# A change to a kernel

A Trainium2 kernel in raw Bass. Each change is traced through the code before it is run; then its result is given, and at the end why.

## The reference

~~~python
import numpy as np
import jax
import jax.numpy as jnp
def _softmax(x, axis=-1):
    return jax.nn.softmax(x, axis=axis)
def _gelu(x):
    return jax.nn.gelu(x, approximate=True)
def _silu(x):
    return jax.nn.silu(x)
def _sigmoid(x):
    return jax.nn.sigmoid(x)
def _layernorm(x, axis=-1, eps=1e-05):
    m = jnp.mean(x, axis=axis, keepdims=True)
    v = jnp.var(x, axis=axis, keepdims=True)
    return (x - m) / jnp.sqrt(v + eps)
def _scatter_add(tgt, idx, src, axis=0):
    return tgt.at[idx].add(src)
def _segment_sum(src, seg, n):
    return jax.ops.segment_sum(src, seg, n)
kernel_name = 'mk_cond_resid_d2_seqx_r4_64bf8c'
def setup_inputs(seed: int=0):
    np.random.seed(seed)
    _w = jnp.asarray
    def _rec_inputs():
        import jax
        import jax.numpy as jnp
        _rk = jax.random.key(seed)
        x = -0.0003929 + 0.9999 * jax.random.normal(jax.random.fold_in(_rk, 1), (16, 256, 512), jnp.float32)
        _lenS = 256 - jax.random.randint(jax.random.fold_in(_rk, 7), (16,), 0, max(1, 256 // 4) + 1, jnp.int32)
        _lenS2 = 256 - jax.random.randint(jax.random.fold_in(_rk, 8), (16,), 0, max(1, 256 // 4) + 1, jnp.int32)
        cond_2048 = 0.00782532 + 1.00527 * jax.random.normal(jax.random.fold_in(_rk, 11), (16, 512), jnp.float32)
        return (x, cond_2048)
    x, cond_2048 = _rec_inputs()
    def _L0_cond_setup():
        import jax, jax.numpy as jnp
        import numpy as np
        HEADS = 16
        EPS = 1e-06
        def _rms_norm(x, g):
            xf = x.astype(jnp.float32)
            y = xf * jax.lax.rsqrt(jnp.mean(xf * xf, axis=-1, keepdims=True) + EPS)
            return y.astype(x.dtype) * g
        key = jax.random.key(seed)
        ks = jax.random.split(key, 6)
        b, n, dim, emb_dim = (4, 512, 512, 512)
        d_head = dim // HEADS
        return {'x': jax.random.normal(ks[0], (b, n, dim), jnp.float32), 'emb': jax.random.normal(ks[1], (b, 1, emb_dim), jnp.float32), 'W_emb': jax.random.normal(ks[2], (emb_dim, 2 * dim), jnp.float32) * emb_dim ** (-0.5), 'b_emb': jnp.zeros((2 * dim,), jnp.float32), 'g_norm': jnp.ones((dim,), jnp.float32), 'W_qkv': jax.random.normal(ks[3], (dim, 3 * dim), jnp.float32) * dim ** (-0.5), 'g_q': jnp.ones((d_head,), jnp.float32), 'g_k': jnp.ones((d_head,), jnp.float32), 'W_out': jax.random.normal(ks[4], (dim, dim), jnp.float32) * dim ** (-0.5)}
    _L0_cond_all = _L0_cond_setup()
    _L0_cond_in = {k: v for k, v in _L0_cond_all.items() if k in ('W_emb', 'b_emb', 'g_norm', 'W_qkv', 'g_q', 'g_k', 'W_out')}
    del _L0_cond_all
    def _L1_cond_setup():
        import jax, jax.numpy as jnp
        import numpy as np
        B, T, D = (16, 128, 512)
        key = jax.random.key(seed)
        k0, k1, k2, k3 = jax.random.split(key, 4)
        scale = 1.0 / np.sqrt(D)
        return {'initial_state': jax.random.normal(k0, (B, D), jnp.float32), 'inputs': jax.random.normal(k1, (B, T, D), jnp.float32), 'W_ih': jax.random.normal(k2, (D, 3 * D), jnp.float32) * scale, 'W_hh': jax.random.normal(k3, (D, 3 * D), jnp.float32) * scale, 'b_ih': jnp.zeros((3 * D,), jnp.float32), 'b_hh': jnp.zeros((3 * D,), jnp.float32)}
    _L1_cond_all = _L1_cond_setup()
    _L1_cond_in = {k: v for k, v in _L1_cond_all.items() if k in ('W_ih', 'W_hh', 'b_ih', 'b_hh')}
    del _L1_cond_all
    return {'x': x, 'cond_2048': cond_2048, 'L0_cond_W_emb': _L0_cond_in['W_emb'], 'L0_cond_b_emb': _L0_cond_in['b_emb'], 'L0_cond_g_norm': _L0_cond_in['g_norm'], 'L0_cond_W_qkv': _L0_cond_in['W_qkv'], 'L0_cond_g_q': _L0_cond_in['g_q'], 'L0_cond_g_k': _L0_cond_in['g_k'], 'L0_cond_W_out': _L0_cond_in['W_out'], 'L1_cond_W_ih': _L1_cond_in['W_ih'], 'L1_cond_W_hh': _L1_cond_in['W_hh'], 'L1_cond_b_ih': _L1_cond_in['b_ih'], 'L1_cond_b_hh': _L1_cond_in['b_hh']}
def reference(x, cond_2048, L0_cond_W_emb, L0_cond_b_emb, L0_cond_g_norm, L0_cond_W_qkv, L0_cond_g_q, L0_cond_g_k, L0_cond_W_out, L1_cond_W_ih, L1_cond_W_hh, L1_cond_b_ih, L1_cond_b_hh):
    import jax
    import jax.numpy as jnp
    def _L0_cond_ref(x, emb, W_emb, b_emb, g_norm, W_qkv, g_q, g_k, W_out):
        import jax, jax.numpy as jnp
        import numpy as np
        HEADS = 16
        EPS = 1e-06
        def _rms_norm(x, g):
            xf = x.astype(jnp.float32)
            y = xf * jax.lax.rsqrt(jnp.mean(xf * xf, axis=-1, keepdims=True) + EPS)
            return y.astype(x.dtype) * g
        b, n, dim = x.shape
        h = HEADS
        d = dim // h
        scale_shift = emb @ W_emb + b_emb
        scale, shift = jnp.split(scale_shift, 2, axis=-1)
        xn = _rms_norm(x, g_norm) * (1.0 + scale) + shift
        qkv = xn @ W_qkv
        qkv = qkv.reshape(b, n, 3, h, d)
        q, k, v = jnp.moveaxis(qkv, 2, 0)
        q = jnp.swapaxes(q, 1, 2)
        k = jnp.swapaxes(k, 1, 2)
        v = jnp.swapaxes(v, 1, 2)
        q = _rms_norm(q, g_q)
        k = _rms_norm(k, g_k)
        logits = jnp.einsum('bhqd,bhkd->bhqk', q, k) * d ** (-0.5)
        attn = jax.nn.softmax(logits, axis=-1)
        o = jnp.einsum('bhqk,bhkd->bhqd', attn, v)
        o = jnp.swapaxes(o, 1, 2).reshape(b, n, dim)
        return o + o @ W_out
    def _L1_cond_ref(initial_state, inputs, W_ih, W_hh, b_ih, b_hh):
        import jax, jax.numpy as jnp
        import numpy as np
        B, T, D = (16, 128, 512)
        def cell(h, x):
            gi = x @ W_ih + b_ih
            gh = h @ W_hh + b_hh
            i_r, i_z, i_n = jnp.split(gi, 3, axis=-1)
            h_r, h_z, h_n = jnp.split(gh, 3, axis=-1)
            r = jax.nn.sigmoid(i_r + h_r)
            z = jax.nn.sigmoid(i_z + h_z)
            n = jnp.tanh(i_n + r * h_n)
            h_new = (1.0 - z) * n + z * h
            return (h_new, h_new)
        xs = jnp.swapaxes(inputs, 0, 1)
        _, hs = jax.lax.scan(cell, initial_state, xs)
        return jnp.swapaxes(hs, 0, 1)
    x = x + _L0_cond_ref(x, cond_2048[:, None, :], L0_cond_W_emb, L0_cond_b_emb, L0_cond_g_norm, L0_cond_W_qkv, L0_cond_g_q, L0_cond_g_k, L0_cond_W_out)
    x = x + _L1_cond_ref(cond_2048, x, L1_cond_W_ih, L1_cond_W_hh, L1_cond_b_ih, L1_cond_b_hh)
    return x
_drawn_inputs = setup_inputs
def setup_inputs(seed=0):
    import zlib
    import numpy as np
    out = dict(_drawn_inputs(seed))
    spreads = {'L0_cond_b_emb': (0.0, 0.1),
     'L0_cond_g_norm': (1.0, 0.2),
     'L0_cond_g_q': (1.0, 0.6),
     'L0_cond_g_k': (1.0, 0.6),
     'L1_cond_b_ih': (0.0, 0.311),
     'L1_cond_b_hh': (0.0, 0.499)}
    factors = {}
    for name, (base, spread) in spreads.items():
        noise = np.random.default_rng([zlib.crc32(name.encode()), seed]).standard_normal(out[name].shape)
        drawn = base * np.exp(spread * noise) if base else spread * noise
        out[name] = jnp.asarray(drawn.astype(out[name].dtype))
    for name, factor in factors.items():
        out[name] = (out[name] * factor).astype(out[name].dtype)
    return out
~~~

## The kernel

This version passes the check below. Parts that the changes do not touch are left out, as marked.

~~~python
from contextlib import ExitStack
import concourse.bass as bass
from concourse import mybir
F32 = mybir.dt.float32
F32R = mybir.dt.float32r
BF16 = mybir.dt.bfloat16
ALU = mybir.AluOpType
ACT = mybir.ActivationFunctionType
AXX = mybir.AxisListType.X
NB = 16
T = 256
D = 512
NH = 16
DH = 32
KC = 4
ST = 8
NT = T // ST
EPS = 1e-6
ADDR = 16512
class Sem:
    def __init__(self, handle):
        self.h = handle
        self.n = 0
    def up(self, k):
        self.n += k
        return (self, self.n)
class Queues:
    def __init__(self):
        self.q = {}
    def put(self, engine, fn, waits, sem, k):
        tok = sem.up(k) if sem is not None else None
        self.q.setdefault(engine, []).append((list(waits), fn, sem, k))
        return tok
    def emit(self, engine, eng):
        reached = {}
        for waits, fn, sem, k in self.q.get(engine, []):
            for tok in waits:
                if tok is None:
                    continue
                s, v = tok
                if reached.get(id(s), 0) < v:
                    eng.wait_ge(s.h, v)
                    reached[id(s)] = v
            ins = fn(eng)
            if sem is not None:
                ins.then_inc(sem.h, k)
def cond_resid_kernel(nc, x, cond, W_emb, b_emb, g_norm, W_qkv, g_q, g_k, W_out, W_ih, W_hh, b_ih, b_hh, out):
    gscr = nc.dram_tensor("gscr", [NT, 128, 3 * D], F32, kind="Internal").ap()
    xscr = nc.dram_tensor("xscr", [NB, T, D], F32, kind="Internal").ap()
    with ExitStack() as ctx:
        def sem(name):
            return Sem(ctx.enter_context(nc.semaphore(name)))
        Q = Queues()
        def pe(fn, *waits, inc=None):
            return Q.put("pe", fn, waits, inc, 1)
        def dve(fn, *waits, inc=None):
            return Q.put("dve", fn, waits, inc, 1)
        def act(fn, *waits, inc=None):
            return Q.put("act", fn, waits, inc, 1)
        before = [None]
        def pool(fn, *waits, inc):
            before[0] = Q.put("pool", fn, [before[0], *waits], inc, 1)
            return before[0]
        def dma(dst, src, *waits, inc):
            return Q.put("sp", lambda e: e.dma_start(dst, src), waits, inc, 16)
        arena = ctx.enter_context(nc.sbuf_tensor("arena", [128, 207 * 1024 // 4], F32))
        base = [ADDR]
        def sb(name, shape, dt=F32):
            n = 2 if dt == BF16 else 4
            for k in shape[1:]:
                n *= k
            h = nc.alloc_sbuf_tensor_at(name, shape, dt, offset=base[0])
            base[0] += (n + 31) // 32 * 32
            assert base[0] <= ADDR + 207 * 1024, name
            return h[:]
        ident = sb("ident", [128, 128])
# ... lines 77 to 95 left out
        bias = sb("bias", [128, 3 * D])
# ... lines 97 to 100 left out
        st = [(sb(f"kst{e}", [128, 4, 2, KC, 128], F32R), sb(f"qst{e}", [128, 4, 2, KC, 128], F32R)) for e in range(2)]
# ... lines 102 to 107 left out
        xl = sb("xl", [128, KC, T], F32R)
# ... lines 109 to 114 left out
        x1s = sb("x1s", [128, 2, D])
        V = sb("V", [128, 2, 2, D])
        sq = sb("sq", [128, 2, D])
        P = sb("P", [128, 2, 4, T])
        PT = sb("PT", [128, 4, 2, 128])
        base[0] = a_st
        wemb = sb("wemb", [128, KC, 2 * D])
        wstage = sb("wstage", [128, KC, 3 * D])
        cnat = sb("cnat", [NB, D])
        vnat = sb("vnat", [14, 128])
        assert base[0] <= a_kh
        base[0] = a_w
        whh = sb("whh", [128, KC, 3 * D])
        wih = sb("wih", [128, KC, 3 * D])
        assert base[0] <= a_st
        GI = sb("GI", [128, 2, ST, 4, 128])
        assert base[0] <= a_st + 2 * 16384
        base[0] = a_kh
        nat = sb("nat", [128, 2, 3 * D])
        x1T = sb("x1T", [128, 2, KC, 128])
        assert base[0] <= a_xf
        x1n = sb("x1n", [128, 2, D])
        assert base[0] <= a_xh
        outG = sb("outG", [128, 2, ST, 128])
        assert base[0] <= a_xb
        hG = sb("hG", [128, 2, 128])
        hT = sb("hT", [128, 128])
        bhn = sb("bhn", [128, 128])
        v_r, v_u, v_v, v_w, v_n, v_az, v_z, v_d = (sb(f"v{k}", [128, 128]) for k in range(8))
        assert base[0] <= a_xb + 8192
        bhh = outG.rearrange("p e s f -> p (e s f)")[:, 0:3 * D]
        ps = ctx.enter_context(nc.psum_tensor("ps", [128, 8, 512], F32))
        pS = [ps[:, 2 * e:2 * e + 2, :].rearrange("p a (j t) -> p (a j) t", t=T) for e in range(2)]
        pP = ps[:, 4:6, :].rearrange("p a (j k t) -> p (a j) k t", j=2, k=2)
        pO = [ps[:, 6, 128 * e:128 * e + 128] for e in range(2)]
        pR = [ps[:, 6, 256 + 128 * e:384 + 128 * e] for e in range(2)]
        pM = ps[:, 7, :]
        (s_lc, s_lwe, s_lw, s_lwo, s_x, s_xr, s_id, s_cT, s_cTs, s_ss, s_aff, s_ws, s_wi, s_ssx, s_rx, s_xs, s_xT, s_xn,
         s_xh, s_xlo, s_qkv, s_raw, s_sq, s_red, s_rq, s_nrm, s_qT, s_qTs, s_kTs, s_kst, s_qst, s_v, s_S, s_mx, s_ex, s_ri,
         s_rb, s_P, s_pa, s_pd, s_rT, s_pv, s_o, s_op, s_x1) = (
            sem(n) for n in ("s_lc s_lwe s_lw s_lwo s_x s_xr s_id s_cT s_cTs s_ss s_aff s_ws s_wi s_ssx s_rx s_xs s_xT s_xn "
                             "s_xh s_xlo s_qkv s_raw s_sq s_red s_rq s_nrm s_qT s_qTs s_kTs s_kst s_qst s_v s_S s_mx s_ex s_ri "
                             "s_rb s_P s_pa s_pd s_rT s_pv s_o s_op s_x1").split())
        s_xo = [sem("s_xo0"), sem("s_xo1")]
        xtok = {}
        def x_load(b):
            xtok["x"] = dma(xb, x[b].rearrange("(i p) d -> p i d", p=128), xtok.get("xT"), inc=s_x)
        x_load(0)
        dma(cnat, cond, inc=s_lc)
        dma(vnat[0:8, :], b_emb.rearrange("(c p) -> c p", p=128), inc=s_lc)
        dma(vnat[8:12, :], g_norm.rearrange("(c p) -> c p", p=128), inc=s_lc)
        for j in range(4):
            dma(vnat[12:13, 32 * j:32 * j + 32], g_q.rearrange("(o p) -> o p", o=1), inc=s_lc)
            t_cs = dma(vnat[13:14, 32 * j:32 * j + 32], g_k.rearrange("(o p) -> o p", o=1), inc=s_lc)
        t_we = dma(wemb, W_emb.rearrange("(c p) n -> p c n", p=128), inc=s_lwe)
# ... lines 170 to 176 left out
        def x_square(b):
            for i in range(2):
                r = sqn[0] % 2
                sqn[0] += 1
                xtok["ssx"] = act(lambda e, i=i, r=r: e.activation(sq[:, r, :], xb[:, i, :], ACT.Square,
                                                                   accum_out=ssx[:, i:i + 1]),
                                  xtok["x"], sqfree.get(r), xtok.get("rx"), inc=s_ssx)
                sqfree[r] = xtok["ssx"]
            t = pool(lambda e: e.tensor_scalar(msx, ssx, 1.0 / D, EPS, ALU.mult, ALU.add),
                     xtok["ssx"], xtok.get("rx"), inc=s_rx)
            xtok["rx"] = pool(lambda e: e.tensor_tensor(rx, msx, mh[:, 0:2], ALU.pow),
                              t, t_mh, xtok.get("xs"), inc=s_rx)
        def x_scale(b):
            for i in range(2):
                xtok["xs"] = dve(lambda e, i=i: e.tensor_scalar(xb[:, i, :], xb[:, i, :], rx[:, i:i + 1], None, ALU.mult),
                                 xtok["rx"], inc=s_xs)
        misc = {"free": []}
        def x_transpose(b, half):
            v = pM.rearrange("p (c t) -> p c t", c=2)
            waits = [xtok["xs"], t_id, *misc["free"]]
            for k in range(2):
                for i in range(2):
                    c = 2 * half + k
                    last = k == 1 and i == 1
                    tok = pe(lambda e, k=k, i=i, c=c: e.transpose(v[:, k, 128 * i:128 * i + 128],
                                                                  xb[:, i, 128 * c:128 * c + 128], ident),
                             *waits, inc=s_xT if last else None)
            if half:
                xtok["xT"] = tok
# ... lines 206 to 223 left out
        stok = {}
        used = {}
        def project(b, i, g):
            waits = [xtok["xn"], t_ws[g], *misc["free"]]
            m = slice(128 * i, 128 * i + 128)
            n = slice(g * D, (g + 1) * D)
            for c in range(KC):
                for k, (xp, wp) in enumerate(((xh, wqh), (xl, wqh), (xh, wql))):
                    tok = pe(lambda e, c=c, k=k, xp=xp, wp=wp: e.matmul(pM, xp[:, c, m], wp[:, c, n],
                                                                        start=(c == 0 and k == 0),
                                                                        stop=(c == KC - 1 and k == 2)),
                             *waits, inc=s_qkv if (c, k) == (KC - 1, 2) else None)
            xtok["qkv"] = tok
            if g == 2:
# ... lines 238 to 257 left out
        def normalize(b, i, g):
            r, t1, t5 = gtok[(b, i, g)]
            rv = raw[:, r, :].rearrange("p (h d) -> p h d", d=DH)
            t6 = dve(lambda e: e.tensor_tensor(rv, rv, rq[:, r, :].unsqueeze(2).to_broadcast([128, NH, DH]), ALU.mult),
                     t1, t5, inc=s_nrm)
            redfree[("n", r)] = t6
            gtok[(b, i, g)] = (r, t6)
        def turn(b, i, g):
            r, t6 = gtok.pop((b, i, g))
            v = pM.rearrange("p (c t) -> p c t", c=KC)
            waits = [t6, t_id, *misc["free"]]
            for c in range(KC):
                tok = pe(lambda e, c=c: e.transpose(v[:, c, :], raw[:, r, 128 * c:128 * c + 128], ident),
                         *waits, inc=s_qT if c == KC - 1 else None)
            rawfree[r] = tok
            if g == 0:
# ... lines 274 to 282 left out
        def stack(b, g):
            for r in range(4):
                src = ((qh, ql)[r // 2], (kh, kl)[r % 2])[g]
                for j in range(4):
                    t = dma(st[b % 2][1 - g][32 * r:32 * r + 32, j].bitcast(F32), src[32 * j:32 * j + 32].bitcast(F32), gtok[("t", g)],
                            used.get(("S", b - 2)), *t_pre, inc=(s_qst, s_kst)[g])
            stok["qk"[g]] = t
            ready.setdefault(b, []).append(t)
        NU = NB * 8
        at = {}
        def unit(U):
            return U // 8, U % 4, (U % 8) // 4
# ... lines 295 to 307 left out
        def a_exp(U):
            e2 = U % 2
            for j in range(4):
                tok = act(lambda e, j=j: e.activation(P[:, e2, j, :], pS[e2][:, j, :], ACT.Exp, bias=nmx[:, e2, j:j + 1],
                                                      accum_out=rsum[:, e2, j:j + 1]),
                          at[("mx", U)], at.get(("T", U - 2)), at.get(("ri", U - 2)), inc=s_ex if j == 3 else None)
            at[("ex", U)] = tok
            at[("ri", U)] = dve(lambda e: e.reciprocal(rinv[:, e2, :], rsum[:, e2, :]), tok, at.get(("rb", U - 2)), inc=s_ri)
            at[("rb", U)] = dve(lambda e: e.tensor_copy(rB[:, e2, :].rearrange("p (j d) -> p j d", j=4),
                                                        rinv[:, e2, :].unsqueeze(2).to_broadcast([128, 4, DH])),
                                at[("ri", U)], at.get(("rT", U - 2)), inc=s_rb)
# ... lines 319 to 330 left out
            at[("pd", U)] = dve(lambda e: e.tensor_copy(PT[:, 2:4, :, :], pP[:, 2:4, :, :]), at[("T", U)],
                                at.get(("pv", U - 1)), inc=s_pd)
            at[("rc", U)] = act(lambda e: e.copy(rTs[:, e2, :], pR[e2]), at[("rT", U)], at.get(("o", U - 2)), inc=s_pa)
        def a_out(U):
            b, c, i = unit(U)
            e2 = U % 2
            for k in range(2):
                for j in range(4):
                    h = 4 * c + j
                    tok = pe(lambda e, j=j, k=k, h=h: e.matmul(pO[e2][32 * j:32 * j + 32, :],
                                                               V[:, b % 2, k, 32 * h:32 * h + 32], PT[:, j, k, :],
                                                               start=(k == 0), stop=(k == 1)),
                             at[("rc", U)], at[("pd", U)], at.get(("o", U - 1)),
                             inc=s_pv if (j, k) == (3, 1) else None)
            at[("pv", U)] = tok
            if U % 8 == 7:
                used[("pv", b)] = tok
            at[("o", U)] = dve(lambda e: e.tensor_tensor(oT[:, b % 2, c, 128 * i:128 * i + 128], pO[e2], rTs[:, e2, :],
                                                         ALU.mult),
                               tok, at[("rc", U)], used.get(("op", b - 2, i)), inc=s_o)
        def r_load(b):
            xtok["r"] = dma(xres, x[b].rearrange("(i p) d -> p i d", p=128), used.get(("x1", b - 1)), inc=s_xr)
        def out_proj(b, i):
            waits = [at[("o", 8 * b + 4 * i + 3)], t_wi, *misc["free"]]
            for c in range(KC):
                tok = pe(lambda e, c=c: e.matmul(pM, oT[:, b % 2, c, 128 * i:128 * i + 128], wout[:, c, :],
                                                 start=(c == 0), stop=(c == KC - 1)),
                         *waits, inc=s_op if c == KC - 1 else None)
            used[("op", b, i)] = tok
            t = dve(lambda e: e.tensor_tensor(x1s[:, i, :], pM, xres[:, i, :], ALU.add), tok, xtok["r"],
                    used.get(("xo", i)), inc=s_x1)
            misc["free"] = [t]
            if i:
                used[("x1", b)] = t
            used[("xo", i)] = dma(xscr[b, 128 * i:128 * i + 128, :], x1s[:, i, :], t, inc=s_xo[i])
        x_square(0)
        x_scale(0)
        for c in range(KC):
            t_cT = pe(lambda e, c=c: e.transpose(pM[:, NB * c:NB * c + NB], cnat[:, 128 * c:128 * c + 128],
                                                 ident[0:NB, 0:NB]), t_cs, t_id)
        t_vT = pe(lambda e: e.transpose(pM[:, 128:142], vnat, ident[0:14, 0:14]), t_cs, inc=s_cT)
        t_vTs = dve(lambda e: e.tensor_copy(vT, pM[:, 128:142]), t_vT, inc=s_cTs)
        t_cTs = dve(lambda e: e.tensor_copy(condT, pM[:, 0:KC * NB].rearrange("p (c b) -> p c b", c=KC)),
                    t_vT, inc=s_cTs)
        pss = ps[:, 6, 0:2 * KC * NB].rearrange("p (m b) -> p m b", b=NB)
        for m in range(2 * KC):
            for c in range(KC):
                t_ss = pe(lambda e, m=m, c=c: e.matmul(pss[:, m, :], wemb[:, c, 128 * m:128 * m + 128], condT[:, c, :],
                                                       start=(c == 0), stop=(c == KC - 1)),
                          t_cTs, t_we, inc=s_ss if (m, c) == (2 * KC - 1, KC - 1) else None)
        t_a = dve(lambda e: e.tensor_tensor(Aff, pss[:, 0:KC, :], vT[:, 0:KC].unsqueeze(2).to_broadcast([128, KC, NB]),
                                            ALU.add), t_ss, t_vTs, inc=s_aff)
        dve(lambda e: e.tensor_tensor(Shf, pss[:, KC:2 * KC, :], vT[:, KC:2 * KC].unsqueeze(2).to_broadcast([128, KC, NB]),
                                      ALU.add), inc=s_aff)
        t_gq0 = dve(lambda e: e.tensor_scalar(gqs, vT[:, 12:13], float(DH) ** -0.5, None, ALU.mult), inc=s_aff)
        t_gq = dve(lambda e: e.tensor_tensor(gqs, gqs, vT[:, 13:14], ALU.mult), t_gq0, inc=s_aff)
        t_aff = dve(lambda e: e.scalar_tensor_tensor(out=Aff, in0=Aff, scalar=1.0,
                                                     in1=vT[:, 8:12].unsqueeze(2).to_broadcast([128, KC, NB]),
                                                     op0=ALU.add, op1=ALU.mult), t_a, inc=s_aff)
        misc["free"] = [t_cTs]
        t_ws = {}
# ... lines 392 to 424 left out
        def slots(b):
            n, m = b + 1, b + 2
            s = {k: [] for k in range(16)}
            def place(k, f, *a):
                s[k].append(lambda: f(*a))
            if m < NB:
                place(0, x_load, m)
            if n < NB:
                order = [(0, 1), (1, 1), (0, 0), (1, 0)]
                for k, (i, g) in enumerate(order):
                    place(2 * k + 2, normalize, n, i, g)
                    place(2 * k + 3, turn, n, i, g)
                    place(2 * k, project, n, i, g)
                place(5, stack, n, 1)
                place(9, stack, n, 0)
                place(8, project, n, 0, 2)
                place(10, project, n, 1, 2)
            if b:
                place(1, out_proj, b - 1, 1)
            place(3, r_load, b)
            place(11, out_proj, b, 0)
            if m < NB:
                place(6, x_square, m)
                place(10, x_scale, m)
                place(12, x_transpose, m, 0)
                place(14, x_transpose, m, 1)
            return s
        (s_bl, s_bb, s_bz, s_b0, s_bn, s_bias, s_lwh, s_lwi, s_1T, s_1c, s_g, s_gb, s_rn, s_z, s_tr, s_u, s_w, s_n, s_d,
         s_az, s_tz, s_h, s_hc, s_og) = (
            sem(n) for n in ("s_bl s_bb s_bz s_b0 s_bn s_bias s_lwh s_lwi s_1T s_1c s_g s_gb s_rn s_z s_tr s_u s_w s_n s_d "
                             "s_az s_tz s_h s_hc s_og").split())
        s_xl, s_st, s_gl, s_out = ([sem(f"{n}{e}") for e in range(2)] for n in ("s_xl", "s_st", "s_gl", "s_out"))
        bt = {}
        def b_init():
            t_E = [used[("S", NB - 2)], stok["k"], stok["q"], xtok["qkv"]]
            bt["wi"] = dma(wih, W_ih.rearrange("(c p) n -> p c n", p=128), *t_E, inc=s_lwi)
            for j in range(4):
                bt["wh"] = dma(whh[32 * j:32 * j + 32, :, :],
                               W_hh[128 * j:128 * j + 128, :].rearrange("(c f) n -> f c n", c=KC), *t_E, inc=s_lwh)
            dma(bias, b_ih.rearrange("(o n) -> o n", o=1).to_broadcast([128, 3 * D]), inc=s_bl)
            t_bl = dma(bhh, b_hh.rearrange("(o n) -> o n", o=1).to_broadcast([128, 3 * D]), *t_E, inc=s_bl)
            bt["bias"] = dve(lambda e: e.tensor_tensor(bias[:, 0:2 * D], bias[:, 0:2 * D], bhh[:, 0:2 * D], ALU.add),
                             t_bl, inc=s_bias)
            t_bz = pool(lambda e: e.memset(bhn, 0.0), *t_E, inc=s_bz)
            t_hz = pool(lambda e: e.memset(hG, 0.0), inc=s_bz)
            bt["gz"] = pool(lambda e: e.memset(GI, 0.0), inc=s_bz)
            for k in range(3):
                t_bb = dma(bhn[32 * k:32 * k + 4, :], b_hh[2 * D:3 * D].rearrange("(j f) -> j f", j=4), t_bz, inc=s_bb)
            for j in range(4):
                t_h0 = dma(hG[32 * j:32 * j + 16, 1, :], cond[:, 128 * j:128 * j + 128], t_hz, inc=s_b0)
            parts = [v_r, v_u, v_v]
            rest = [bhn, v_w, v_n]
            t = t_bb
            for k in range(3):
                pk = parts[k].bitcast(BF16)[:, 0:128]
                t = dve(lambda e, k=k, pk=pk: e.tensor_copy(pk, rest[k]), t, inc=s_bn)
                if k < 2:
                    t = dve(lambda e, k=k, pk=pk: e.tensor_tensor(rest[k + 1], rest[k], pk, ALU.subtract), t, inc=s_bn)
            t = dve(lambda e: e.memset(bsum, 0.0), t, inc=s_bn)
            t2 = dve(lambda e: e.memset(selb, 0.0), t, inc=s_bn)
            for k in range(3):
                pk = parts[k].bitcast(BF16)[:, 0:128]
                q = slice(32 * k, 32 * k + 32)
                dve(lambda e, q=q, pk=pk: e.tensor_copy(bsum[q, :], pk[q, :]), t2, inc=s_bn)
                bt["bn"] = dve(lambda e, q=q, k=k: e.tensor_copy(selb[q, :].rearrange("p (j m) -> p j m", j=4),
                                                                 ident[q, 32 * k:32 * k + 4].unsqueeze(2)
                                                                 .to_broadcast([32, 4, 32])), t2, inc=s_bn)
            bt[("hc", -1)] = dve(lambda e: e.transpose(hT, hG[:, 1, :]), t_h0, inc=s_hc)
            bt[("h", -1)] = t_h0
        a_scores(0)
        a_exp(0)
        for U in range(NU):
            b = U // 8
            s = slots(b)
            u = U % 8
            if U + 1 < NU:
                a_scores(U + 1)
            if U:
                a_out(U - 1)
            for f in s[2 * u]:
                f()
            a_turn(U)
            if U + 1 < NU:
                a_exp(U + 1)
            for f in s[2 * u + 1]:
                f()
            if U == 8 * (NB - 1) + 1:
                b_init()
        a_out(NU - 1)
        out_proj(NB - 1, 1)
        t_P = [at[("ex", NU - 1)], at[("pa", NU - 1)], at[("pd", NU - 1)], at[("o", NU - 1)]]
        F = [ps[:, 3, :], ps[:, 4, :], ps[:, 5, :]]
        ffree = {}
        gn = [0]
        x_v = xscr.rearrange("b (t s) d -> t s b d", s=ST)
        t_xo = [(s_xo[i], s_xo[i].n) for i in range(2)]
        def load_x1(tt):
            for s in range(ST):
                bt[("xl", tt)] = dma(x1n[16 * s:16 * s + 16, tt % 2, :], x_v[tt, s], t_xo[tt // (NT // 2)],
                                     bt.get(("1T", tt - 2)), inc=s_xl[tt % 2])
        def f_turn(tt):
            v = F[2].rearrange("p (c t) -> p c t", c=KC)
            for c in range(KC):
                tok = pe(lambda e, c=c: e.transpose(v[:, c, :], x1n[:, tt % 2, 128 * c:128 * c + 128], ident),
                         bt[("xl", tt)], bt.get(("1c", tt - 1)), *t_P, inc=s_1T if c == KC - 1 else None)
            bt[("1T", tt)] = tok
            bt[("1c", tt)] = act(lambda e: e.copy(x1T[:, tt % 2, :, :], v), tok, bt.get(("gi", tt - 2)), inc=s_1c)
            if tt + 2 < NT:
                load_x1(tt + 2)
        def f_gate(tt, g, h, c):
            if (h, c) == (0, 0):
                bt["gb"] = gn[0] % 2
                gn[0] += 1
            k = bt["gb"]
            last = (h, c) == (1, KC - 1)
            n = slice(256 * h, 256 * h + 256)
            tok = pe(lambda e: e.matmul(F[k][:, n], x1T[:, tt % 2, c, :], wih[:, c, g * D + 256 * h:g * D + 256 * h + 256],
                                        start=(c == 0), stop=(c == KC - 1)),
                     bt[("1c", tt)], bt["wi"], ffree.get(k), *t_P, inc=s_g if last else None)
            if last:
                t = dve(lambda e: e.tensor_tensor(nat[:, tt % 2, g * D:(g + 1) * D], F[k], bias[:, g * D:(g + 1) * D], ALU.add),
                        tok, bt["bias"], bt.get(("st", tt - 2)), inc=s_gb)
                ffree[k] = t
                if g == 2:
                    bt[("gi", tt)] = tok
                    bt[("st", tt)] = dma(gscr[tt], nat[:, tt % 2, :], t, inc=s_st[tt % 2])
                    if ("used", tt - 2) in bt or tt < 2:
                        load_g(tt)
        def load_g(tt):
            v = gscr[tt].rearrange("(s b) (g j f) -> j s b g f", s=ST, g=3, j=4)
            w = xscr.rearrange("b (t s) (j f) -> t j b s f", s=ST, j=4)
            waits = [bt["gz"], *bt.get(("used", tt - 2), [])]
            for j in range(4):
                dma(GI[32 * j:32 * j + 16, tt % 2, :, 3, :], w[tt, j], t_xo[tt // (NT // 2)], *waits, inc=s_gl[tt % 2])
            for j in range(4):
                for s in range(ST):
                    bt[("gl", tt)] = dma(GI[32 * j:32 * j + 16, tt % 2, s, 0:3, :], v[j, s], bt[("st", tt)], *waits,
                                         inc=s_gl[tt % 2])
        def inject(t):
            pe(lambda e: e.matmul(ps[:, 0, 0:128], ident, GI[:, (t // ST) % 2, t % ST, 0, :], start=True, stop=False,
                                  skip_group_check=True),
               bt[("gl", t // ST)], bt.get(("v", t - 1)), *(t_P if t == 0 else []))
            pe(lambda e: e.matmul(ps[:, 0, 128:256], selb, bsum, start=False, stop=False, skip_group_check=True), bt["bn"])
        whg = whh.rearrange("p c (g n) -> p c g n", g=3)
        def step(t, fill):
            tt, s = t // ST, t % ST
            e2 = tt % 2
            gi = GI[:, e2, s, :, :]
            hp, hn = hG[:, (t + 1) % 2, :], hG[:, t % 2, :]
            for c in range(KC):
                for j in range(4):
                    t_rn = pe(lambda e, c=c, j=j: e.matmul(ps[32 * j:32 * j + 32, 0, 0:256], hT[:, 32 * c:32 * c + 32],
                                                           whg[:, c, 0:3:2, 128 * j:128 * j + 128],
                                                           start=False, stop=(c == KC - 1), skip_group_check=True),
                              bt[("hc", t - 1)], bt["wh"], inc=s_rn if (c, j) == (KC - 1, 3) else None)
            for c in range(KC):
                for j in range(4):
                    t_zz = pe(lambda e, c=c, j=j: e.matmul(ps[32 * j:32 * j + 32, 1, 0:128], hT[:, 32 * c:32 * c + 32],
                                                           whg[:, c, 1, 128 * j:128 * j + 128],
                                                           start=(c == 0), stop=(c == KC - 1)),
                              bt.get(("az", t - 1)), inc=s_z if (c, j) == (KC - 1, 3) else None)
            bt[("tr", t)] = act(lambda e: e.activation(v_r, ps[:, 0, 0:128], ACT.Tanh, scale=0.5), t_rn, bt.get(("v", t - 1)),
                                inc=s_tr)
            bt[("v", t)] = dve(lambda e: e.scalar_tensor_tensor(out=v_v, in0=v_r, scalar=1.0, in1=ps[:, 0, 128:256],
                                                                op0=ALU.add, op1=ALU.mult), bt[("tr", t)], inc=s_u)
            t_w1 = dve(lambda e: e.scalar_tensor_tensor(out=v_w, in0=v_v, scalar=0.5, in1=gi[:, 2, :], op0=ALU.mult,
                                                        op1=ALU.add), bt[("v", t)], bt.get(("n", t - 1)), inc=s_w)
            bt[("n", t)] = act(lambda e: e.activation(v_n, v_w, ACT.Tanh), t_w1, bt.get(("h", t - 1)), inc=s_n)
            bt[("az", t)] = dve(lambda e: e.tensor_tensor(v_az, ps[:, 1, 0:128], gi[:, 1, :], ALU.add), t_zz,
                                bt.get(("tz", t - 1)), inc=s_az)
            bt[("tz", t)] = act(lambda e: e.activation(v_z, v_az, ACT.Tanh, scale=0.5), bt[("az", t)], inc=s_tz)
            t_d1 = dve(lambda e: e.tensor_tensor(v_d, hp, v_n, ALU.subtract), bt[("n", t)], bt[("h", t - 1)], inc=s_d)
            t_d2 = dve(lambda e: e.scalar_tensor_tensor(out=v_d, in0=v_z, scalar=1.0, in1=v_d, op0=ALU.add, op1=ALU.mult),
                       t_d1, bt[("tz", t)], inc=s_d)
            bt[("h", t)] = dve(lambda e: e.scalar_tensor_tensor(out=hn, in0=v_d, scalar=0.5, in1=v_n, op0=ALU.mult,
                                                                op1=ALU.add), t_d2, bt.get(("og", t - 2)), inc=s_h)
            if t < T - 1:
                bt[("hc", t)] = dve(lambda e: e.transpose(hT, hn), bt[("h", t)], t_zz, inc=s_hc)
            for f in fill:
                f()
            bt[("og", t)] = pool(lambda e: e.tensor_tensor(outG[:, e2, s, :], hn, gi[:, 3, :], ALU.add), bt[("h", t)],
                                 bt[("gl", tt)], bt["bias"], bt.get(("out", tt - 2)), inc=s_og)
            if s == ST - 1:
                o_v = out.rearrange("b (t s) (j f) -> t j b s f", s=ST, j=4)
                for j in range(4):
                    bt[("out", tt)] = dma(o_v[tt, j], outG[32 * j:32 * j + 16, e2, :, :], bt[("og", t)], inc=s_out[e2])
                bt[("used", tt)] = [bt[("og", t)], bt[("az", t)], bt[("h", t)]]
                if ("st", tt + 2) in bt:
                    load_g(tt + 2)
            if t < T - 1:
                inject(t + 1)
        def pieces(tt):
            p = [lambda g=g, h=h, c=c: f_gate(tt, g, h, c) for g in range(3) for h in range(2) for c in range(KC)]
            return [lambda: (f_turn(tt), p[0]())] + p[1:]
        load_x1(0)
        load_x1(1)
        for f in pieces(0):
            f()
        todo = [f for tt in range(1, NT) for f in pieces(tt)]
        done = 0
        inject(0)
        for t in range(T):
            n = 5 if done < 24 else 4 if done < 24 + 3 * t else 3
            step(t, todo[done:done + n])
            done = min(done + n, len(todo))
        assert done == len(todo)
        block = ctx.enter_context(nc.Block())
        @block.sync
        def _(eng):
            Q.emit("sp", eng)
            for z in (*s_out, *s_st, *s_xo):
                eng.wait_ge(z.h, z.n)
        @block.tensor
        def _(eng):
            Q.emit("pe", eng)
        @block.vector
        def _(eng):
            Q.emit("dve", eng)
        @block.scalar
        def _(eng):
            Q.emit("act", eng)
        @block.gpsimd
        def _(eng):
            Q.emit("pool", eng)
_INS = ['x', 'cond_2048', 'L0_cond_W_emb', 'L0_cond_b_emb', 'L0_cond_g_norm', 'L0_cond_W_qkv', 'L0_cond_g_q',
        'L0_cond_g_k', 'L0_cond_W_out', 'L1_cond_W_ih', 'L1_cond_W_hh', 'L1_cond_b_ih', 'L1_cond_b_hh']
_OUTS = [((16, 256, 512), 'float32')]
def kernel(**inputs):
# ... lines 653 to 658 left out
    for name in _INS:
        a = _np.ascontiguousarray(inputs[name])
        arrays[f"in_{name}_dram"] = a
        args.append(nc.dram_tensor(f"in_{name}_dram", a.shape, _mybir.dt.from_np(a.dtype), kind="ExternalInput").ap())
    for i, (shape, dtype) in enumerate(_OUTS):
        dt = _mybir.dt.from_np(_np.dtype(dtype))
        args.append(nc.dram_tensor(f"out_{i}_dram", shape, dt, kind="ExternalOutput").ap())
# ... lines 666 to 670 left out
~~~

## The check

Each version is built for the chip and then run in the instruction-level simulator with its race detector on. The run must end, and the outputs must be finite and agree with the reference within bounds. A version can fail by a data race, a semaphore race, a deadlock, NaN or inf, wrong values, a read of memory that it has not written, or a refusal by the build. The simulator fills memory that was never written with NaN and refuses most reads of bytes that still belong to an earlier tile. The race detector takes semaphore waits and drains, with what follows from them, as order. Queue order serves between TensorE's matmuls and transposes, except in the row-tile case below; on another engine it does not order a compute instruction's write after an earlier compute instruction's read, whatever the distance. It also counts as data races, when nothing orders them, two engines on one PSUM bank and 32-partition quadrant, reads included; two matmuls from different row tiles of one tiling mode into one bank and quadrant; and two Pool instructions in which different Q7 cores both read or both write the same 16 partitions, the cores being counted from each operand's start partition. A wait on an engine's compute instruction covers its earlier compute instructions. Most reads of SBUF or PSUM bytes last written under another tensor's name are refused, padding included.

## Change 1, to the kernel above

~~~diff
--- before.py
+++ after.py
@@ -45,8 +45,8 @@
             if sem is not None:
                 ins.then_inc(sem.h, k)
 def cond_resid_kernel(nc, x, cond, W_emb, b_emb, g_norm, W_qkv, g_q, g_k, W_out, W_ih, W_hh, b_ih, b_hh, out):
-    gscr = nc.dram_tensor("gscr", [NT, 128, 3 * D], F32, kind="Internal").ap()
-    xscr = nc.dram_tensor("xscr", [NB, T, D], F32, kind="Internal").ap()
+    gscr = nc.dram_tensor("gscr", [NT, 128, 4, 3, 128], F32, kind="Internal").ap()
+    xscr = nc.dram_tensor("xscr", [T, NB, D], F32, kind="Internal").ap()
     with ExitStack() as ctx:
         def sem(name):
             return Sem(ctx.enter_context(nc.semaphore(name)))
@@ -140,7 +140,7 @@
         hG = sb("hG", [128, 2, 128])
         hT = sb("hT", [128, 128])
         bhn = sb("bhn", [128, 128])
-        v_r, v_u, v_v, v_w, v_n, v_az, v_z, v_d = (sb(f"v{k}", [128, 128]) for k in range(8))
+        v_r, v_u, v_v, v_w, v_n, v_z, v_d = (sb(f"v{k}", [128, 128]) for k in range(7))
         assert base[0] <= a_xb + 8192
         bhh = outG.rearrange("p e s f -> p (e s f)")[:, 0:3 * D]
         ps = ctx.enter_context(nc.psum_tensor("ps", [128, 8, 512], F32))
@@ -362,7 +362,7 @@
             misc["free"] = [t]
             if i:
                 used[("x1", b)] = t
-            used[("xo", i)] = dma(xscr[b, 128 * i:128 * i + 128, :], x1s[:, i, :], t, inc=s_xo[i])
+            used[("xo", i)] = dma(xscr[128 * i:128 * i + 128, b, :], x1s[:, i, :], t, inc=s_xo[i])
         x_square(0)
         x_scale(0)
         for c in range(KC):
@@ -448,15 +448,82 @@
                 place(10, x_scale, m)
                 place(12, x_transpose, m, 0)
                 place(14, x_transpose, m, 1)
+            if n == NB:
+                place(2, b_init)
+                place(12, first_turn)
+                for g in range(3):
+                    place(13 + g, first_gate, g)
             return s
         (s_bl, s_bb, s_bz, s_b0, s_bn, s_bias, s_lwh, s_lwi, s_1T, s_1c, s_g, s_gb, s_rn, s_z, s_tr, s_u, s_w, s_n, s_d,
-         s_az, s_tz, s_h, s_hc, s_og) = (
+         s_tz, s_h, s_hc, s_og) = (
             sem(n) for n in ("s_bl s_bb s_bz s_b0 s_bn s_bias s_lwh s_lwi s_1T s_1c s_g s_gb s_rn s_z s_tr s_u s_w s_n s_d "
-                             "s_az s_tz s_h s_hc s_og").split())
+                             "s_tz s_h s_hc s_og").split())
         s_xl, s_st, s_gl, s_out = ([sem(f"{n}{e}") for e in range(2)] for n in ("s_xl", "s_st", "s_gl", "s_out"))
         bt = {}
+        t_P = []
+        F = [ps[:, 3, :], ps[:, 4, :], ps[:, 5, :]]
+        ffree = {}
+        gn = [0]
+        x_v = xscr.rearrange("(t s) b d -> t (s b) d", s=ST)
+        def t_xo(tt):
+            i = tt // (NT // 2)
+            return (s_xo[i], s_xo[i].n)
+        def load_x1(tt):
+            bt[("xl", tt)] = dma(x1n[:, tt % 2, :], x_v[tt], t_xo(tt), *bt["E"], bt.get(("1T", tt - 2)), inc=s_xl[tt % 2])
+        def f_turn(tt, bank=F[2], free=()):
+            v = bank.rearrange("p (c t) -> p c t", c=KC)
+            for c in range(KC):
+                tok = pe(lambda e, c=c: e.transpose(v[:, c, :], x1n[:, tt % 2, 128 * c:128 * c + 128], ident),
+                         bt[("xl", tt)], bt.get(("1c", tt - 1)), *(free or t_P), inc=s_1T if c == KC - 1 else None)
+            bt[("1T", tt)] = tok
+            bt[("1c", tt)] = act(lambda e: e.copy(x1T[:, tt % 2, :, :], v), tok, bt.get(("gi", tt - 2)), inc=s_1c)
+            if 2 <= tt + 2 < NT:
+                load_x1(tt + 2)
+        def f_gate(tt, g, h, c):
+            if (h, c) == (0, 0):
+                bt["gb"] = gn[0] % 2
+                gn[0] += 1
+            k = bt["gb"]
+            last = (h, c) == (1, KC - 1)
+            n = slice(256 * h, 256 * h + 256)
+            tok = pe(lambda e: e.matmul(F[k][:, n], x1T[:, tt % 2, c, :], wih[:, c, g * D + 256 * h:g * D + 256 * h + 256],
+                                        start=(c == 0), stop=(c == KC - 1)),
+                     bt[("1c", tt)], bt["wi"], *ffree.get(k, t_P), inc=s_g if last else None)
+            if last:
+                ffree[k] = [store_gate(tt, g, F[k], tok)]
+        def store_gate(tt, g, bank, tok):
+            t = dve(lambda e: e.tensor_tensor(nat[:, tt % 2, g * D:(g + 1) * D], bank, bias[:, g * D:(g + 1) * D], ALU.add),
+                    tok, bt["bias"], bt.get(("st", tt - 2)), inc=s_gb)
+            bt[("st", tt)] = dma(gscr[tt, :, :, g, :], nat[:, tt % 2, g * D:(g + 1) * D].rearrange("p (j f) -> p j f", j=4),
+                                 t, inc=s_st[tt % 2])
+            if g == 2:
+                bt[("gi", tt)] = tok
+                if ("used", tt - 2) in bt or tt < 2:
+                    load_g(tt)
+            return t
+        def first_turn():
+            load_x1(0)
+            load_x1(1)
+            f_turn(0, pM, misc["free"])
+            misc["free"] = [bt[("1c", 0)]]
+        def first_gate(g):
+            waits = [bt[("1c", 0)], bt["wi"], *misc["free"]]
+            for c in range(KC):
+                tok = pe(lambda e, c=c: e.matmul(pM, x1T[:, 0, c, :], wih[:, c, g * D:(g + 1) * D],
+                                                 start=(c == 0), stop=(c == KC - 1)),
+                         *waits, inc=s_g if c == KC - 1 else None)
+            misc["free"] = [store_gate(0, g, pM, tok)]
+        def load_g(tt):
+            v = gscr[tt].rearrange("(s b) j g f -> j b s (g f)", s=ST)
+            w = xscr.rearrange("(t s) b (j f) -> t j b s f", s=ST, j=4)
+            waits = [bt["gz"], *bt.get(("used", tt - 2), [])]
+            for j in range(4):
+                dma(GI[32 * j:32 * j + 16, tt % 2, :, 3, :], w[tt, j], t_xo(tt), *waits, inc=s_gl[tt % 2])
+            for j in range(4):
+                bt[("gl", tt)] = dma(GI[32 * j:32 * j + 16, tt % 2, :, 0:3, :].rearrange("p s g f -> p s (g f)"), v[j],
+                                     bt[("st", tt)], *waits, inc=s_gl[tt % 2])
         def b_init():
-            t_E = [used[("S", NB - 2)], stok["k"], stok["q"], xtok["qkv"]]
+            t_E = bt["E"] = [used[("S", NB - 2)], stok["k"], stok["q"], xtok["qkv"]]
             bt["wi"] = dma(wih, W_ih.rearrange("(c p) n -> p c n", p=128), *t_E, inc=s_lwi)
             for j in range(4):
                 bt["wh"] = dma(whh[32 * j:32 * j + 32, :, :],
@@ -508,62 +575,15 @@
                 a_exp(U + 1)
             for f in s[2 * u + 1]:
                 f()
-            if U == 8 * (NB - 1) + 1:
-                b_init()
         a_out(NU - 1)
         out_proj(NB - 1, 1)
-        t_P = [at[("ex", NU - 1)], at[("pa", NU - 1)], at[("pd", NU - 1)], at[("o", NU - 1)]]
-        F = [ps[:, 3, :], ps[:, 4, :], ps[:, 5, :]]
-        ffree = {}
-        gn = [0]
-        x_v = xscr.rearrange("b (t s) d -> t s b d", s=ST)
-        t_xo = [(s_xo[i], s_xo[i].n) for i in range(2)]
-        def load_x1(tt):
-            for s in range(ST):
-                bt[("xl", tt)] = dma(x1n[16 * s:16 * s + 16, tt % 2, :], x_v[tt, s], t_xo[tt // (NT // 2)],
-                                     bt.get(("1T", tt - 2)), inc=s_xl[tt % 2])
-        def f_turn(tt):
-            v = F[2].rearrange("p (c t) -> p c t", c=KC)
-            for c in range(KC):
-                tok = pe(lambda e, c=c: e.transpose(v[:, c, :], x1n[:, tt % 2, 128 * c:128 * c + 128], ident),
-                         bt[("xl", tt)], bt.get(("1c", tt - 1)), *t_P, inc=s_1T if c == KC - 1 else None)
-            bt[("1T", tt)] = tok
-            bt[("1c", tt)] = act(lambda e: e.copy(x1T[:, tt % 2, :, :], v), tok, bt.get(("gi", tt - 2)), inc=s_1c)
-            if tt + 2 < NT:
-                load_x1(tt + 2)
-        def f_gate(tt, g, h, c):
-            if (h, c) == (0, 0):
-                bt["gb"] = gn[0] % 2
-                gn[0] += 1
-            k = bt["gb"]
-            last = (h, c) == (1, KC - 1)
-            n = slice(256 * h, 256 * h + 256)
-            tok = pe(lambda e: e.matmul(F[k][:, n], x1T[:, tt % 2, c, :], wih[:, c, g * D + 256 * h:g * D + 256 * h + 256],
-                                        start=(c == 0), stop=(c == KC - 1)),
-                     bt[("1c", tt)], bt["wi"], ffree.get(k), *t_P, inc=s_g if last else None)
-            if last:
-                t = dve(lambda e: e.tensor_tensor(nat[:, tt % 2, g * D:(g + 1) * D], F[k], bias[:, g * D:(g + 1) * D], ALU.add),
-                        tok, bt["bias"], bt.get(("st", tt - 2)), inc=s_gb)
-                ffree[k] = t
-                if g == 2:
-                    bt[("gi", tt)] = tok
-                    bt[("st", tt)] = dma(gscr[tt], nat[:, tt % 2, :], t, inc=s_st[tt % 2])
-                    if ("used", tt - 2) in bt or tt < 2:
-                        load_g(tt)
-        def load_g(tt):
-            v = gscr[tt].rearrange("(s b) (g j f) -> j s b g f", s=ST, g=3, j=4)
-            w = xscr.rearrange("b (t s) (j f) -> t j b s f", s=ST, j=4)
-            waits = [bt["gz"], *bt.get(("used", tt - 2), [])]
-            for j in range(4):
-                dma(GI[32 * j:32 * j + 16, tt % 2, :, 3, :], w[tt, j], t_xo[tt // (NT // 2)], *waits, inc=s_gl[tt % 2])
-            for j in range(4):
-                for s in range(ST):
-                    bt[("gl", tt)] = dma(GI[32 * j:32 * j + 16, tt % 2, s, 0:3, :], v[j, s], bt[("st", tt)], *waits,
-                                         inc=s_gl[tt % 2])
+        t_P[:] = [at[("ex", NU - 1)], at[("pa", NU - 1)], at[("pd", NU - 1)], at[("o", NU - 1)]]
         def inject(t):
             pe(lambda e: e.matmul(ps[:, 0, 0:128], ident, GI[:, (t // ST) % 2, t % ST, 0, :], start=True, stop=False,
                                   skip_group_check=True),
                bt[("gl", t // ST)], bt.get(("v", t - 1)), *(t_P if t == 0 else []))
+            pe(lambda e: e.matmul(ps[:, 1, 0:128], ident, GI[:, (t // ST) % 2, t % ST, 1, :], start=True, stop=False,
+                                  skip_group_check=True), bt.get(("tz", t - 1)))
             pe(lambda e: e.matmul(ps[:, 0, 128:256], selb, bsum, start=False, stop=False, skip_group_check=True), bt["bn"])
         whg = whh.rearrange("p c (g n) -> p c g n", g=3)
         def step(t, fill):
@@ -581,8 +601,8 @@
                 for j in range(4):
                     t_zz = pe(lambda e, c=c, j=j: e.matmul(ps[32 * j:32 * j + 32, 1, 0:128], hT[:, 32 * c:32 * c + 32],
                                                            whg[:, c, 1, 128 * j:128 * j + 128],
-                                                           start=(c == 0), stop=(c == KC - 1)),
-                              bt.get(("az", t - 1)), inc=s_z if (c, j) == (KC - 1, 3) else None)
+                                                           start=False, stop=(c == KC - 1), skip_group_check=True),
+                              inc=s_z if (c, j) == (KC - 1, 3) else None)
             bt[("tr", t)] = act(lambda e: e.activation(v_r, ps[:, 0, 0:128], ACT.Tanh, scale=0.5), t_rn, bt.get(("v", t - 1)),
                                 inc=s_tr)
             bt[("v", t)] = dve(lambda e: e.scalar_tensor_tensor(out=v_v, in0=v_r, scalar=1.0, in1=ps[:, 0, 128:256],
@@ -590,9 +610,8 @@
             t_w1 = dve(lambda e: e.scalar_tensor_tensor(out=v_w, in0=v_v, scalar=0.5, in1=gi[:, 2, :], op0=ALU.mult,
                                                         op1=ALU.add), bt[("v", t)], bt.get(("n", t - 1)), inc=s_w)
             bt[("n", t)] = act(lambda e: e.activation(v_n, v_w, ACT.Tanh), t_w1, bt.get(("h", t - 1)), inc=s_n)
-            bt[("az", t)] = dve(lambda e: e.tensor_tensor(v_az, ps[:, 1, 0:128], gi[:, 1, :], ALU.add), t_zz,
-                                bt.get(("tz", t - 1)), inc=s_az)
-            bt[("tz", t)] = act(lambda e: e.activation(v_z, v_az, ACT.Tanh, scale=0.5), bt[("az", t)], inc=s_tz)
+            bt[("tz", t)] = act(lambda e: e.activation(v_z, ps[:, 1, 0:128], ACT.Tanh, scale=0.5), t_zz, bt.get(("h", t - 1)),
+                                inc=s_tz)
             t_d1 = dve(lambda e: e.tensor_tensor(v_d, hp, v_n, ALU.subtract), bt[("n", t)], bt[("h", t - 1)], inc=s_d)
             t_d2 = dve(lambda e: e.scalar_tensor_tensor(out=v_d, in0=v_z, scalar=1.0, in1=v_d, op0=ALU.add, op1=ALU.mult),
                        t_d1, bt[("tz", t)], inc=s_d)
@@ -608,23 +627,19 @@
                 o_v = out.rearrange("b (t s) (j f) -> t j b s f", s=ST, j=4)
                 for j in range(4):
                     bt[("out", tt)] = dma(o_v[tt, j], outG[32 * j:32 * j + 16, e2, :, :], bt[("og", t)], inc=s_out[e2])
-                bt[("used", tt)] = [bt[("og", t)], bt[("az", t)], bt[("h", t)]]
-                if ("st", tt + 2) in bt:
+                bt[("used", tt)] = [bt[("og", t)], bt[("h", t)]]
+                if ("gi", tt + 2) in bt:
                     load_g(tt + 2)
             if t < T - 1:
                 inject(t + 1)
         def pieces(tt):
             p = [lambda g=g, h=h, c=c: f_gate(tt, g, h, c) for g in range(3) for h in range(2) for c in range(KC)]
             return [lambda: (f_turn(tt), p[0]())] + p[1:]
-        load_x1(0)
-        load_x1(1)
-        for f in pieces(0):
-            f()
         todo = [f for tt in range(1, NT) for f in pieces(tt)]
         done = 0
         inject(0)
         for t in range(T):
-            n = 5 if done < 24 else 4 if done < 24 + 3 * t else 3
+            n = 5 if done < 24 else 4 if done < 3 * t + 12 else 3
             step(t, todo[done:done + n])
             done = min(done + n, len(todo))
         assert done == len(todo)
~~~

### Trace

1. The diff, in order.
 - `gscr` becomes [NT,128,4,3,128] and `xscr` becomes [T,NB,D].
 - `v_az` goes, so seven v tiles remain.
 - The `xscr` store is re-indexed.
 - `slots(15)` gains `b_init` at 2, `first_turn` at 12 and `first_gate` at 13 to 15.
 - `s_az` goes.
 - The gate helpers move up. `load_x1` is one DMA, and `gscr` is stored per g on `s_st`.
 - Tile 0 uses bank 7, and `t_P` is filled late.
 - `inject` adds a z matmul into bank 1. The z matmuls take `start=False`, and `tz` reads PSUM.
 - `used` loses `az`, the load test becomes `("gi", tt + 2)`, and the fill pacing uses `3 * t + 12`.

2. DRAM layouts. `xscr[128 * i:128 * i + 128, b, :]` writes row t, batch b. `"(t s) b d -> t (s b) d"` merges adjacent dims, so partition 16s+b of `x1n` holds (t=8tt+s, b). The gate store writes `gscr[tt, :, :, g, :]`, [128,4,128], from a `nat` slice viewed (j f), the same shape. The reload `v[j]` is [b 16, s 8, 384], and the destination `GI[..., 0:3, :]` merges (g f) with strides 128 and 1, giving [16,8,384]. `w[tt, j]` is [16,8,128] into plane 3. Shapes and meaning agree.

3. Does `t_xo(tt)`, now evaluated at call time, catch enough? `load_x1(0)`, `(1)` and `(2)` run at slot 12, and `out_proj(15, 0)` ran at slot 11. So `s_xo[0].n` is 16*16=256, the final value. Tiles 16 and up use `s_xo[1].n` from inside `step`, after `out_proj(NB - 1, 1)`. Time rows 8tt..8tt+7 belong to half tt//16. Every read has its full count.

4. `b_init` at slot 2 runs at U=121, before `a_turn(121)`. Its `t_E` names `S` of batch 14, the stacks of batch 15 and `qkv`, all queued during batch 14 or before. SP therefore waits only for older PE and DMA work and for Pool's memsets behind `t_E`, and DVE waits on DMAs behind that, so no cycle forms. `r_load(15)` now follows on SP; its `x1` token comes from slot 1. The body of a_turn is partly left out; none of the printed lines ties it to these buffers.

5. Are aliased bytes free when tile 0 is computed early? `x1n` (over xf) is written by a DMA with `*bt["E"]`. `x1T` (over ql) is written by ACT after the transposes, which wait `xl`. `nat` is written by DVE after `bt["bias"]`, which waits `t_bl`=32 on `s_bl`; that needs the bhh DMA, itself behind `t_E`. GI (32768 bytes) covers only st[0], batch 14's pair, and is memset by Pool after E. The E chain protects all four.

6. Bank 7. `out_proj(15,0)` leaves `misc["free"]` as its DVE read. `first_turn` passes that as `free`, the transposes wait for it, ACT `1c` reads, and free becomes [1c]. `first_gate(0)` waits that, `store_gate` reads on DVE, and gates 1 and 2 wait that read. `out_proj(15,1)` waits the third one. For b=15 no project, turn or x_transpose is placed, so from slot 11 on bank 7 has no other printed user.

7. Is `t_P` empty when used? `f_gate` first runs in `step(0)`, after `t_P[:] = ...`, and both `ffree.get(k, t_P)` and `free or t_P` read the same list then. Banks 3, 4 and 5 are first touched by tile 1, behind ex, pa, pd and o. The empty-list window contains only `first_*` calls, which do not need it.

8. `s_st` carries three DMAs per tile: tile 0 brings 48 and tile 2 brings 96. Could tile 2's increments fill tile 0's wait? Each tile-2 DVE write waits `("st", 0)`, which is 48 and needs all three, and its DMA follows that write. `load_g` runs only after g==2, so it holds the last token. The switch to the `gi` test prevents a load with a partial `st`.

9. Pacing. `done` after steps 0 to 4 is 5, 10, 15, 20, 25. At t=5, 25<27 gives 29; at t=6, 29<30 gives 33; at t=7, 33<33 is false, giving 36; from there it is 3(t+1)+12. `inject(8)` at the end of step 7 needs 24: present. Before `inject(8tt)` done is 24tt+12. Tile tt finishes at step 8tt-5, while `used` of tt-2 was set at step 8tt-9, so `load_g` fires in `store_gate`, once. The end is capped at 744=31*24, so the assertion holds.

10. z accumulation. `inject(t+1)` writes all of bank 1 columns 0:128 with `start=True`, after `bt.get(("tz", t))`. The z matmuls then add in the four column tiles. The Trainium skill (PSUM page) says `first_mm` clears bits of its own bank only, so bank 0's opened group is intact when `selb` lands in 128:256. All of these span K=128, hence no differing row tiles. Plane 1 holds the z input with both biases, and its idle rows are zero from the memset.

11. Dropped `az` waits. Bank 1's reader is now ACT `tz(t)`, which waits `t_zz`; the next writer, the injection, waits `tz(t)`, and later z matmuls follow it on PE. `v_z` is rewritten by `tz(t)` after `("h", t-1)`, which covers `t_d2(t-1)`'s read. `hT` is still overwritten after `t_zz`. At t=0, `inject(0)`'s first matmul waits `t_P`, and the bank 1 one follows it on PE.

12. Is GI's slot free when `used` lists only og and h? At t=7, h(7) follows `t_d2` and so tz(7), t_zz and every earlier PE injection. `gi[:, 2]` was read by `t_w1`, ahead of n and d1. Plane 3 is covered by og. The z plane's new PE reader is therefore covered.

13. Remaining v-tile writes. `v_v` at t waits tr(t), behind hc(t-1), h(t-1), n(t-1) and so `t_w1(t-1)`. The tiles move down inside the same window, and v_z is written before it is read. x1n slot 0 is reloaded for tile 2 after `("1T", 0)`; x1T slot 0 is rewritten after `("gi", 0)`, set by `first_gate(2)`. SP order at slot 12 (loads 0, 1, 2) depends on PE transposes that need only load 0, so no deadlock.

14. Weighing. No fault was found. The riskiest new access is the full-bank z injection against the ACT read of bank 1, ordered by `bt.get(("tz", t - 1))`; next is the early use of aliased x1n, ordered by `*bt["E"]`. The forecast is a pass, with residual doubt for the lines left out.

Verdict before the run: it passes the check (chance of passing: 88 in 100).

### Result

The version passed the check.

## Why change 1 passed

A near version produced NaN or inf:

~~~text
NonfiniteError: gscr has 32768 nan elements, 66.66666666666666%
~~~

From that version to this one:

~~~diff
--- before.py
+++ after.py
@@ -629,5 +629,5 @@
                     bt[("out", tt)] = dma(o_v[tt, j], outG[32 * j:32 * j + 16, e2, :, :], bt[("og", t)], inc=s_out[e2])
                 bt[("used", tt)] = [bt[("og", t)], bt[("h", t)]]
-                if ("st", tt + 2) in bt:
+                if ("gi", tt + 2) in bt:
                     load_g(tt + 2)
             if t < T - 1:
~~~

The easiest place to break is the reload of `gscr`, because `store_gate` now sets `bt[("st", tt)]` after every gate instead of once per tile. The presence of that key no longer means that the tile is complete. `load_g(tt + 2)` is kept right by `if ("gi", tt + 2) in bt`, since `bt[("gi", tt)] = tok` stands only under `if g == 2`.

The near version tests `("st", tt + 2)`. By the end of step 7, 36 pieces have been issued: 24 for tile 1 and 12 for tile 2. Gate 0 of tile 2 ends at its piece 8 and gate 1 would end at 16, so `("st", 2)` exists and `("gi", 2)` does not. `load_g(2)` then waits for the gate 0 store alone and reads all three gates. One `v[j]` holds 16*8*384 = 49152 elements, and two gates of it are 32768, or 66.67 %, exactly the message. The message names `gscr` but no tile; tile 2 is inferred as the first that this test loads, since the element count would be the same for a later tile loaded at the same point.

In the passing version tile 2's load is issued from `store_gate` at g == 2, in step 11, with a token behind all three stores. The deciding rule, that the simulator fills memory never written with NaN, is the check's; the key's changed meaning is in the code.

The trace in hindsight. The forecast was right. Step 8 decided it: it named the partial `st` and the `gi` test that prevents a load on it. These two statements are false. Step 9, "Tile tt finishes at step 8tt-5", fails for tile 1: that gives step 3, but 20 pieces are issued by then, and the 24th falls in step 4, where the count reaches 25; it holds from tile 2 on. Step 14, "the full-bank z injection", is wrong: the matmul writes columns 0:128 of 512, as step 10 had it. Neither changes the finding. Step 4 leaned on a partly left-out `a_turn`, and step 5 on unprinted addresses of the xf and kh areas; the pass settles both for the simulator. Chip behaviour was not run.

To carry over. When one store per tile is split into several that update the same token key, check every test for that key's presence: it may now hold after the first part, so the reload must be tied to a mark set only by the last part.
